# A change to a kernel

A Trainium2 kernel in raw Bass. Each change is traced through the code before it is run; then its result is given, and at the end why.

## The inputs

From the reference program:

~~~python
kernel_name = 'mk_conv_preact_d2_conv_nchw384_r2_e15f68'
~~~

The reference program's inputs, by name, type and shape:

~~~text
x: float32 [16, 192, 32, 32]
L0_conv_in_proj_w: float32 [844, 192]
L0_conv_conv_w: float32 [448, 1, 3, 3]
L0_conv_conv_b: float32 [448]
L0_conv_dt_bias: float32 [12]
L0_conv_A_log: float32 [12]
L0_conv_D: float32 [12]
L0_conv_norm_w: float32 [384]
L0_conv_norm_b: float32 [384]
L0_conv_out_proj_w: float32 [192, 384]
L1_conv_W_proj: float32 [416, 192]
L1_conv_b_proj: float32 [416]
L1_conv_A_log: float32 [192, 16]
L1_conv_D: float32 [192]
L1_conv_dt_bias: float32 [192]
L1_conv_W_out: float32 [192, 192]
L1_conv_b_out: float32 [192]
~~~

## The kernel

This version passes the check below. Parts that the changes do not touch are left out, as marked.

~~~python
from contextlib import ExitStack
import concourse.bass as bass
from concourse import mybir
ALU = mybir.AluOpType
ACT = mybir.ActivationFunctionType
F32 = mybir.dt.float32
BF16 = mybir.dt.bfloat16
AX_X = mybir.AxisListType.X
P = 128
B, C, H, W = 16, 192, 32, 32
L = H * W
Q = 128
NCH = L // Q
CB_ = C - P
GROUP = 6
GEPS = 1e-5
LEPS = 1e-5
DI = 384
NS = 32
NH = 12
HD = 32
XM = DI // P
CONVD = DI + 2 * NS
PROJ0 = 2 * DI + 2 * NS + NH
ZD = DI + NH
HPB = 4
NRB = NH // HPB
MASKED = -1e30
S1 = 16
PROJ1 = 2 * C + 2 * S1
BLK = 32
SG = P // BLK
NG = S1 // SG
NB = C // BLK
WB = P // BLK
HALF = L // 2
# ... lines 37 to 43 stand in the diff
CONV_ORDER = (0, 3, 1, 2)
CONV_AT = (3, 5, 7, 10)
IM_AT = (2, 3, 4, 7)
IM_FILLS = (2, 6, 4, 9)
CONV_BANKS = ((6, 7), (4, 5), (6, 7), (4, 5))
BC_CONV = 1
PW = W + 1
TAPW = 6
IML = (H + 2) * PW + 1
IMB = (H // 2 + 2) * PW + 1
STAGE = IML + 2
BSTAGE = IMB + 2
SSD_AT = 13
SSD_LAST = 9
PRE_AT = SSD_AT + 2 * (NCH - 1) + SSD_LAST
P1_AT = (4, 4, 5, 7, 7, 8, 9, 10)
EARLY_AT = 41
END_AT = (38, 10)
END_STEPS = 4
COL_DB, COL_D, COL_BC = C, 2 * P, 2 * C
WCOLS = 2 * C + 2 * S1
PIECE = (0, 2)
MID = 1
P1_TILES = (("dA", 0), ("BC", 0), ("xA", 0), ("xdB", 0), ("xdB", 1), ("dA", 1), ("xA", 1), ("BC", 1))
K_BC, K_XA, K_MID, K_D2, K_X2 = 2, 3, 5, 6, 7
K_ALL = len(P1_TILES)
BC_STORE_AT, MID_STORE_AT, LAST_STORE_AT = 5, 6, 8
OUT_AT = 19
SLOTS_DU, DRING, WRING, HRING, CRING = 4, 3, 2, 3, 6
LEAD = 3
BATCH = 2
BATCHES = UNITS // BATCH
HALF_BATCHES = HU // BATCH
WIDE = NG * WB
WIDE_BATCHES = WIDE // BATCH
def unit(i):
    p = i % HU
    if p < WIDE:
        return p // WB, p % WB
    return (p - WIDE) // (NB - WB), WB + (p - WIDE) % (NB - WB)
def last_of_group(i0, g):
# ... lines 85 to 94 stand in the diff
FIRST_USE = [min(i for i in range(UNITS) if block_load(i) == j) for j in range(LOADS)]
LAST_USE = [max(i for i in range(UNITS) if block_load(i) == j) for j in range(LOADS)]
class Signal:
    def __init__(self, sem, per_image):
        self.sem, self.per_image = sem, per_image
    def at(self, n, k):
        return n * self.per_image + k
class Steps:
    def __init__(self, eng, raised, n):
        self.eng, self.raised, self.n, self.done = eng, raised, n, 0
    def __call__(self, ins):
        self.done += 1
        ins.then_inc(self.raised.sem, 1)
        self.eng.wait_ge(self.raised.sem, self.raised.at(self.n, self.done))
def build(nc, scratch, x_d, inw_d, cw_d, cb_d, dtb_d, alog0_d, d0_d, nw_d, nb_d, outw_d,
          wp_d, bp_d, alog1_d, d1_d, dtb1_d, wo_d, bo_d, out_d):
    with ExitStack() as ctx:
        def sb(name, shape, dt=F32):
            return ctx.enter_context(nc.sbuf_tensor(name, shape, dt))
        def sem(name):
            return ctx.enter_context(nc.semaphore(name))
        def sig(name, per_image):
            return Signal(sem(name), per_image)
        bank = [ctx.enter_context(nc.psum_tensor(f"bank{i}", [P, 512], F32)) for i in range(8)]
        B_GATE, B_OUT, B_YSUM = 0, 1, 2
        B_XY, B_CBT, B_STATE = 3, 4, 5
        B_LAST = ((6, 7), (0, 1))
        FILL_BANKS = (3, 4, 5)
        B_CSUM = 3
        ROW_BANKS = (6, 6, 7)
        P1_BANKS = (3, 4, 5, 6, 7, 3, 5, 6)
        ident = sb("ident", [P, P])
# ... lines 127 to 189 left out
        at = [0]
# ... lines 191 to 199 left out
        im = [ssd[:, o:o + 2 * IML].rearrange("p (k d) -> p k d", d=IML) for o in (6 * HALF, 0)]
        imb = ssd[:, 6 * HALF + 2 * IML:6 * HALF + 2 * IML + 2 * IMB].rearrange("p (k d) -> p k d", d=IMB)
        x1a = [sb(f"x1a{p}", [P, L]) for p in range(2)]
        x1b = [sb(f"x1b{p}", [CB_, L]) for p in range(2)]
        xcm = sb("xcm", [P, 3, HALF])
        bcrep = sb("bcrep", [P, NG, 2, HALF])
        delta = sb("delta", [P, 3, HALF])
        u1 = sb("u1", [P, 3, HALF])
        durep = sb("durep", [P, SLOTS_DU, 2, HALF])
        dec = sb("dec", [P, DRING, HALF])
        def decay_of(i):
            return dec[:, DECAY_HOME[i] - 8, :] if DECAY_HOME[i] >= 8 else bank[DECAY_HOME[i]][:, :]
        wr = sb("wr", [P, WRING, HALF])
        bcm = ssd[0:2 * S1, 12 * HALF:14 * HALF].rearrange("p (h t) -> p h t", h=2)
        kept = scratch.rearrange("a w c l -> a (w c l)").rearrange("a (h c k t) -> a h c k t", h=2, c=C, k=2)
        bc_d = nc.dram_tensor("bc_rows", (2, S1, 2, HALF), F32, kind="Internal").ap()
        hst = sb("hst", [P, HRING, HALF])
        carry = sb("carry", [P, HU])
        hc = sb("hc", [P, CRING, HALF])
        cwr = hc[:, 0, 0:8 * 9].rearrange("p (b t) -> p b t", t=9)
        eye = hc[:, 1, 0:BLK]
        y1a = sb("y1a", [P, HALF])
        y1b = sb("y1b", [P, HALF])
        attv = ssd[:, 0:2 * NH * Q]
        sp_e = attv[:, 0:3 * HALF].rearrange("p (c d) -> p c d", d=HALF)
        sp_l = attv[:, 3 * HALF:6 * HALF].rearrange("p (c d) -> p c d", d=HALF)
# ... lines 226 to 258 left out
        row_ps = sig("row_ps", NCH * NRB)
        row_exp = sig("row_exp", NCH * NRB)
# ... lines 261 to 276 left out
        gated = sig("gated", NCH)
        o0_ps = sig("o0_ps", NCH)
        x1_ready = sig("x1_ready", 2 * NCH)
# ... lines 280 to 292 left out
        w_made = sig("w_made", UNITS)
        decay_ready = sig("decay_ready", UNITS)
        scanned = sig("scanned", UNITS)
        carried = sig("carried", HU)
        hc_ready = sig("hc_ready", UNITS)
        y_sum_ps = sig("y_sum_ps", BATCHES)
        y1_copied = sig("y1_copied", 4)
        x1_ps = sig("x1_ps", 4)
        o1_ps = sig("o1_ps", 4)
# ... lines 302 to 362 left out
        def _(sp):
# ... lines 364 to 410 left out
            assert n[0] == NLOADS, n
# ... lines 412 to 422 left out
            def read_block(j, par):
                hf, k = divmod(j, NB)
                src = kept[par, hf, k * BLK:(k + 1) * BLK, :, :].rearrange("d k t -> d (k t)").unsqueeze(1)
                dst = durep[:, j % SLOTS_DU, :, :].rearrange("p k t -> p (k t)")
                sp.dma_start(dst, bc(src, [BLK, SG, 2 * HALF])).then_inc(du_read[j % SLOTS_DU].sem, 16)
            def read_rows(hf, g):
                src = bc_d[hf, SG * g:SG * (g + 1), :, :].rearrange("n w t -> n (w t)").unsqueeze(0)
                dst = bcrep[:, g, :, :].rearrange("p w t -> p (w t)")
                sp.dma_start(dst, bc(src, [BLK, SG, 2 * HALF])).then_inc(bc_read[g].sem, 16)
            def reads(b, s, par, prev):
                if s == 0:
                    sp.wait_ge(kept_first.sem, kept_first.at(b, 16 * 2))
                    read_block(0, par)
                    read_block(1, par)
                    sp.wait_ge(kept_bc.sem, kept_bc.at(b, 16 * 2))
                    read_rows(0, 0)
                if s == 1:
                    if prev:
                        sp.wait_ge(scanned.sem, scanned.at(b - 1, LAST_USE[LOADS - 2] + 1))
                    read_block(2, par)
                    read_rows(0, 1)
                if s == 2:
                    if prev:
                        sp.wait_ge(scanned.sem, scanned.at(b - 1, LAST_USE[LOADS - 1] + 1))
                    read_block(3, par)
                    if prev:
                        sp.wait_ge(hc_ready.sem, hc_ready.at(b - 1, last_of_group(HU, 2) + 1))
                    read_rows(0, 2)
                if s == 3:
                    if prev:
                        sp.wait_ge(hc_ready.sem, hc_ready.at(b - 1, last_of_group(HU, 3) + 1))
                    read_rows(0, 3)
                for j in range(SLOTS_DU, LOADS):
                    free = LAST_USE[j - SLOTS_DU]
                    if s == free + LEAD:
                        sp.wait_ge(scanned.sem, scanned.at(b, free + 1))
                        read_block(j, par)
                for g in range(NG):
                    free = last_of_group(0, g)
                    if s == free + LEAD + 1:
                        sp.wait_ge(hc_ready.sem, hc_ready.at(b, free + 1))
                        read_rows(1, g)
            def shifted_copies(n, u, scan):
                m = CONV_ORDER[u]
                sp.wait_ge(fill_copied.sem, fill_copied.at(n, IM_FILLS[u]))
                if m == 1 and scan:
                    sp.wait_ge(delta_ready.sem, delta_ready.at(n - 1, 3))
                if m == 2:
                    sp.wait_ge(conv_ps.sem, conv_ps.at(n, 1))
                src, dst, w, slot = (stage[m % 2], im[m % 2], IML, m % 2) if m < XM else (bcst, imb, IMB, 2)
                for q in range(2):
                    for x in range(2):
                        for k in range(2):
# ... lines 476 to 482 stand in the diff
                        sp.dma_start(out_d[b - 1, P:C, :], x1b[1 - par][:, :]).then_inc(stored.sem, 16)
                    if scan:
                        for at, piece, kept in ((MID_STORE_AT, MID, kept_mid), (LAST_STORE_AT, 2, kept_second)):
                            if s == at:
                                sp.wait_ge(delta_ready.sem, delta_ready.at(b, piece + 1))
                                keep(par, 0, delta, piece, kept)
                                sp.wait_ge(u1_later.sem, u1_later.at(b, piece))
                                keep(par, 1, u1, piece, kept)
# ... lines 491 to 497 stand in the diff
                    if first:
                        for u, at in enumerate(IM_AT):
                            if s == at:
                                shifted_copies(b + 1, u, scan)
                if first:
                    sp.wait_ge(u1_first.sem, u1_first.at(b + 1, 1))
                    keep(1 - par, 1, u1, 0, kept_first)
                    if scan:
                        sp.wait_ge(hc_ready.sem, hc_ready.at(b, last_of_group(HU, 0) + 1))
                    keep(1 - par, 0, delta, 0, kept_first)
                    sp.wait_ge(p1_copied.sem, p1_copied.at(b + 1, K_BC))
                    keep_rows(0)
            traffic(-1, 1, False, False, True, True)
            traffic(0, 0, True, False, True, True)
            with sp.Fori(0, (B - 4) // 2) as i:
                traffic(2 * i + 1, 1, True, True, True, True)
                traffic(2 * i + 2, 0, True, True, True, True)
            traffic(B - 3, 1, True, True, True, True)
            traffic(B - 2, 0, True, True, True, False)
            traffic(B - 1, 1, True, True, False, False)
            traffic(B, 0, False, True, False, False)
            sp.wait_ge(stored.sem, B * 32)
        @block.gpsimd
        def _(pool):
            done = [0]
            def made_before(ins):
                done[0] += 1
                ins.then_inc(s_pool, 1)
                pool.wait_ge(s_pool, done[0])
            made_before(nc.gpsimd.memset(wt1b[CB_:P, :], 0.0))
            made_before(nc.gpsimd.memset(wt0b[CB_:P, :], 0.0))
            made_before(nc.gpsimd.memset(xnb[CB_:P, :], 0.0))
# ... lines 530 to 558 left out
            nc.gpsimd.memset(carry[:, :], 0.0).then_inc(s_const, 1)
# ... lines 560 to 588 left out
                nc.gpsimd.tensor_tensor(lrs[:, c % 2:c % 2 + 1], lve[:, c % 2:c % 2 + 1], neghalf[:, 0:1],
                                        ALU.pow).then_inc(lrs_ready.sem, 1)
            def first_block(n, s):
                c = chunk_at(s, 1)
                if c >= 0:
                    if c < NCH - 1:
                        scaled_x(n, c)
                    else:
                        pool.wait_ge(xt_copied.sem, xt_copied.at(n, NCH))
                c = chunk_at(s, 2)
                if c >= 0:
                    plus_dx(n, c)
                c = chunk_at(s, 4)
                if c >= 0:
                    layer_rstd(n, c)
                if s == PRE_AT + 3:
                    group_rstd(n, 1)
            def second_half(n, s, par):
                for piece in (MID, 2):
                    if s == piece + 1:
                        pool.wait_ge(delta_ready.sem, delta_ready.at(n, piece + 1))
                        pool.wait_ge(p1_copied.sem, p1_copied.at(n, (K_MID, K_X2)[piece - 1]))
                        nc.gpsimd.tensor_tensor(u1[:, piece, :], delta[:, piece, :], xcm[:, piece, :], ALU.mult).then_inc(u1_later.sem, 1)
            def states_by_c(n, i, prev):
                hf, (g, k) = i // HU, unit(i)
                pool.wait_ge(scanned.sem, scanned.at(n, i + 1))
                if k == 0:
                    pool.wait_ge(bc_read[g].sem, bc_read[g].at(n, 16 * (hf + 1)))
                if i == last_of_group(0, 0):
                    pool.wait_ge(kept_bc.sem, kept_bc.at(n, 16 * 4))
                if i >= CRING or prev:
                    pool.wait_ge(y_sum_ps.sem, y_sum_ps.at(n, (i - CRING) // BATCH + 1))
# ... lines 621 to 632 stand in the diff
                        first_block(b + 1, s)
                    if more and s == EARLY_AT + 4:
                        group_rstd(b + 2, 0)
            group_rstd(0, 0)
            passes(pool, run)
        @block.scalar
        def _(act):
            nc.scalar.preload_act_table_set(EXP_LN)
            act.wait_ge(s_const, 2)
            for j, (_, n, kn, outs) in enumerate(jobs):
                act.wait_ge(s_wps, j + 1)
                for dst, s, w in outs:
                    src = bank[j % 8][0:kn, s:s + w]
                    nc.scalar.copy(dst, src).then_inc(s_wev, 1)
            act.wait_ge(s_wload, 16 * NLOADS)
            nc.scalar.activation(aneg0[:, :], aneg0[:, :], ACT.Exp).then_inc(s_wev, 1)
            nc.scalar.activation(aneg1[:, :], aneg1[:, :], ACT.Exp).then_inc(s_wev, 1)
            act.wait_ge(s_prep, PREPS)
            def staged(t, r0):
                return t[:, r0 * PW + 1:r0 * PW + 1 + 16 * PW].rearrange("p (r w) -> p r w", w=PW)[:, :, 0:W]
            def copy_conv(n, u):
                m = CONV_ORDER[u]
                act.wait_ge(conv_ps.sem, conv_ps.at(n, u + 1))
                for h in range(2):
                    t = slice(h * HALF, (h + 1) * HALF)
                    for q in range(2):
                        if m < XM:
                            r, r0 = slice(q * 64, q * 64 + 64), slice(h * 64, h * 64 + 64)
                            bias = cb if q == h else cbx
                            ins = nc.scalar.activation(xs[m][r, t], bank[CONV_BANKS[u][q]][r0, :], ACT.Silu, bias=bias[r0, m:m + 1])
                        else:
                            r = slice(64 * h + NS * q, 64 * h + NS * (q + 1))
# ... lines 665 to 668 left out
            def copy_fill(n, k):
                ps = bank[FILL_BANKS[k % 3]]
                act.wait_ge(fill_ps.sem, fill_ps.at(n, k + 1))
                if k == 6:
                    ins = nc.scalar.copy(dtx[:, :, :].rearrange("p c h -> p (c h)"), ps[:, 0:NCH * NH])
                elif k == 4:
                    ins = nc.scalar.copy(staged(bcst, 1), ps[:, :].rearrange("p (r w) -> p r w", w=W))
                elif k == 5:
                    r = 17 * PW + 1
                    nc.scalar.copy(bcst[0:64, r:r + W], ps[0:64, 0:W])
                    ins = nc.scalar.copy(bcst[64:P, 1:W + 1], ps[64:P, 0:W])
                else:
# ... lines 681 to 683 left out
                    ins = nc.scalar.copy(staged(stage[m % 2], 1 + 16 * h), ps[:, :].rearrange("p (r w) -> p r w", w=W))
                ins.then_inc(fill_copied.sem, 1)
            def exp_rows(n, c, r):
                act.wait_ge(row_ps.sem, row_ps.at(n, NRB * c + r + 1))
# ... lines 688 to 695 left out
                ins.then_inc(row_exp.sem, 1)
            def first_block(n, s, step, par, last, again):
# ... lines 698 to 730 left out
                if c >= 0:
# ... lines 732 to 737 left out
                    nc.scalar.copy(xtok[:, c % 2, :], bank[B_XY][:, :]).then_inc(xt_copied.sem, 1)
# ... lines 739 to 743 left out
            def copy_projected(n, k, last):
                act.wait_ge(p1_ps.sem, p1_ps.at(n, k + 1))
                if k == 0 and last:
                    act.wait_ge(kept_mid.sem, kept_mid.at(n - 1, 16 * 4))
                    act.wait_ge(kept_second.sem, kept_second.at(n - 1, 16 * 2))
                what, h = P1_TILES[k]
                ps = bank[P1_BANKS[k]]
                if what == "xdB":
                    rows_h = slice(h * CB_, (h + 1) * CB_)
                    nc.scalar.copy(xcm[rows_h, MID, :], ps[0:CB_, :])
                    nc.scalar.copy(delta[rows_h, MID, :], ps[CB_:P, :]).then_inc(p1_copied.sem, 1)
                elif what == "BC":
                    nc.scalar.copy(bcm[:, h, :], ps[0:2 * S1, :]).then_inc(p1_copied.sem, 1)
                else:
                    dst = {"dA": delta, "xA": xcm}[what][:, PIECE[h], :]
                    nc.scalar.copy(dst, ps[:, :]).then_inc(p1_copied.sem, 1)
            def softplus_parts(n, h, step):
                cc = slice(h, h + 1)
                act.wait_ge(p1_copied.sem, p1_copied.at(n, (1, K_MID, K_D2)[h]))
                act.wait_ge(y_ps.sem, y_ps.at(n, NCH))
                step(nc.scalar.activation(sp_e[:, cc, :], delta[:, cc, :], ACT.Abs))
                nc.scalar.activation(sp_e[:, cc, :], sp_e[:, cc, :], ACT.Exp, scale=-1.0).then_inc(spe_ready.sem, 1)
                act.wait_ge(spe_ready.sem, spe_ready.at(n, h + 1))
                nc.scalar.activation(sp_l[:, cc, :], sp_e[:, cc, :], ACT.Ln, bias=1.0).then_inc(spl_ready.sem, 1)
            def second_half(n, s, par, step):
                if s == 0:
                    softplus_parts(n, MID, step)
                if s == 1:
                    softplus_parts(n, 2, step)
            def decay(n, i, prev, first):
                (g, k), j = unit(i), block_load(i)
                if i == FIRST_USE[j]:
                    read = du_read[j % SLOTS_DU]
                    act.wait_ge(read.sem, read.at(n, 16 * (j // SLOTS_DU + 1)))
# ... lines 778 to 788 stand in the diff
            def copy_wide(n, hf):
                act.wait_ge(y_sum_ps.sem, y_sum_ps.at(n, HALF_BATCHES * hf + WIDE_BATCHES))
                nc.scalar.copy(y1a[:, :], bank[B_YSUM][:, :]).then_inc(y1_copied.sem, 1)
            def copy_rest(n, hf):
                r = slice(hf * CB_, (hf + 1) * CB_)
                act.wait_ge(y_sum_ps.sem, y_sum_ps.at(n, HALF_BATCHES * (hf + 1)))
                nc.scalar.copy(y1b[r, :], bank[B_YSUM][r, :]).then_inc(y1_copied.sem, 1)
            def finish(n, s, h, par):
                j = s - END_AT[h]
                t = slice(h * HALF, (h + 1) * HALF)
                if j == 1:
                    act.wait_ge(o1_ps.sem, o1_ps.at(n, 2 * h + 1))
                    nc.scalar.activation(x1a[par][:, t], bank[B_LAST[h][0]][:, :], ACT.Identity,
                                         bias=boc[:, 0:1]).then_inc(out_ready.sem, 1)
                if j == 3:
                    act.wait_ge(o1_ps.sem, o1_ps.at(n, 2 * h + 2))
                    nc.scalar.activation(x1b[par][:, t], bank[B_LAST[h][1]][0:CB_, :], ACT.Identity,
                                         bias=boc[0:CB_, 1:2]).then_inc(out_ready.sem, 1)
# ... lines 807 to 828 stand in the diff
                        finish(b - 1, s, 1, 1 - par)
                    if scan:
                        finish(b, s, 0, par)
                assert not first or step.done == ACT_STEPS, step.done
            passes(act, run)
        @block.vector
        def _(dve):
            dve.wait_ge(s_const, 2)
            nc.vector.tensor_reduce(sel[:, :], ident[:, :].rearrange("p (c n) -> p c n", n=SG), AX_X, ALU.add).then_inc(s_prep, 1)
            nc.vector.tensor_reduce(eye, ident[:, :].rearrange("p (g c) -> p c g", c=BLK), AX_X, ALU.add).then_inc(s_prep, 1)
            dve.wait_ge(s_wload, 16 * NLOADS)
            dve.wait_ge(s_prep, 2)
            wv = wcv[:, :, :].rearrange("p (f b) c -> p f b c", f=2)
            taps = [BLK, 24, BLK]
            for r in range(4):
                rows = slice(r * BLK, (r + 1) * BLK)
                for off, tap in ((0, r % 2), (1, 2)):
                    if off == 0 or r % 2:
                        w = cwr[rows, :, :].rearrange("p b t -> p (b t)")[:, tap::3]
                        nc.vector.tensor_tensor(wv[rows, off, :, :], bc(eye[rows, :].unsqueeze(1), taps),
                                                bc(w.unsqueeze(2), taps), ALU.mult).then_inc(s_prep, 1)
            dve.wait_ge(s_wev, copies[-1] + 2)
            nc.vector.tensor_scalar(diag1a[:, :], ident[:, :], d1c[:, 0:1], None, ALU.mult).then_inc(s_prep, 1)
            nc.vector.tensor_scalar(diag1b[:, :], ident[:, :], d1c[:, 1:2], None, ALU.mult).then_inc(s_prep, 1)
            nc.vector.tensor_scalar(aneg0[:, :], aneg0[:, :], -1.0, None, ALU.mult).then_inc(s_prep, 1)
            nc.vector.tensor_scalar(aneg1[:, :], aneg1[:, :], -1.0, None, ALU.mult).then_inc(s_prep, 1)
            dve.wait_ge(s_prep, PREPS)
            def channel_stats(t, k, n, h):
                return nc.vector.bn_stats(st[0:n, k, h, :], t[:, h * HALF:(h + 1) * HALF])
            def channel_moments():
                nc.vector.memset(spare[:, :], 0.0)
                nc.vector.bn_aggr(mv[:, 0, :], st[:, 0, :, :].rearrange("p a s -> p (a s)")).then_inc(stats_ready.sem, 1)
                nc.vector.bn_aggr(mv[0:CB_, 1, :], st[0:CB_, 1, :, :].rearrange("p a s -> p (a s)")).then_inc(stats_ready.sem, 1)
# ... lines 862 to 908 left out
            def attention(n, c):
                dve.wait_ge(row_exp.sem, row_exp.at(n, NRB * (c + 1)))
# ... lines 911 to 1002 left out
                d = delta[:, cc, :]
                softplus(d, sp_e[:, cc, :], sp_l[:, cc, :], u1[:, cc, :], d, step).then_inc(delta_ready.sem, 1)
            def inputs(n, i, prev):
                hf, (g, k), j = i // HU, unit(i), block_load(i)
                if i == FIRST_USE[j]:
                    read = du_read[j % SLOTS_DU]
                    dve.wait_ge(read.sem, read.at(n, 16 * (j // SLOTS_DU + 1)))
                if k == 0:
                    dve.wait_ge(bc_read[g].sem, bc_read[g].at(n, 16 * (hf + 1)))
                for free, store, kept_all in ((LAST_USE[0], kept_mid, 16 * 4), (LAST_USE[2], kept_second, 16 * 2)):
                    if i == free:
                        dve.wait_ge(store.sem, store.at(n, kept_all))
                if i >= WRING or prev:
                    dve.wait_ge(scanned.sem, scanned.at(n, i - WRING + 1))
                nc.vector.tensor_tensor(wr[:, i % WRING, :], durep[:, j % SLOTS_DU, 1, :], bcrep[:, g, 0, :],
                                        ALU.mult).then_inc(w_made.sem, 1)
            def scan_unit(n, i, prev):
                hf, g = i // HU, i % HU
                dve.wait_ge(decay_ready.sem, decay_ready.at(n, i + 1))
                dve.wait_ge(w_made.sem, w_made.at(n, i + 1))
                if i >= HRING or prev:
                    dve.wait_ge(hc_ready.sem, hc_ready.at(n, i - HRING + 1))
                    if HRING <= i < HU + HRING:
                        dve.wait_ge(carried.sem, carried.at(n, i - HRING + 1))
                if hf:
                    dve.wait_ge(carried.sem, carried.at(n, g + 1))
                nc.vector.tensor_tensor_scan(hst[:, i % HRING, :], decay_of(i), wr[:, i % WRING, :],
                                             carry[:, g:g + 1] if hf else 0.0, ALU.mult, ALU.add).then_inc(scanned.sem, 1)
            early = Steps(dve, dve_early_steps, 0)
            loaded_stats(0, early)
            group_deviation(0, 0, early)
            group_variance(0, 0)
            def run(b, par, scan, end, first, more):
# ... lines 1036 to 1051 stand in the diff
                    if first:
                        first_block_later(b + 1, s, step, 1 - par, end)
                    if more and s == EARLY_AT:
                        loaded_stats(b + 2, early)
                    if more and s == EARLY_AT + 2:
                        group_deviation(b + 2, 0, early)
                    if more and s == EARLY_AT + 3:
                        group_variance(b + 2, 0)
                assert not first or step.done == DVE_STEPS, step.done
            passes(dve, run)
        @block.tensor
        def _(pe):
            pe.wait_ge(s_const, 2)
            pe.wait_ge(s_wload, 16 * NLOADS)
            for j, (src, n, kn, outs) in enumerate(jobs):
                if j >= 8:
                    pe.wait_ge(s_wev, copies[j - 8])
                nc.tensor.transpose(bank[j % 8][0:kn, 0:n], src, ident[0:n, 0:n]).then_inc(s_wps, 1)
            pe.wait_ge(s_prep, PREPS)
            pe.wait_ge(s_wev, copies[-1])
            def mm(out, lhsT, rhs, start, stop):
                return nc.tensor.matmul(out, lhsT, rhs, start=start, stop=stop, skip_group_check=True)
            def group_sum(out, stats):
                for m in range(2):
                    mm(out[:, m:m + 1], ga[:, m * P:(m + 1) * P], stats[0], True, False)
                    ins = mm(out[:, m:m + 1], gb[:, m * P:(m + 1) * P], stats[1], False, True)
                return ins
            def group_means(n, g):
                pe.wait_ge(stats_ready.sem, stats_ready.at(n, 2 * g + 2))
                group_sum(bank[4 - g][:, 0:2], (mv[:, 0, 0:1], mv[:, 1, 0:1])).then_inc(gmean_ps.sem, 1)
            def group_variances(n, g):
                pe.wait_ge(gdev_ready.sem, gdev_ready.at(n, g + 1))
                group_sum(bank[4][:, 2:4], (gq[:, 0:1], gq[:, 1:2])).then_inc(gvar_ps.sem, 1)
            def fill(n, k):
# ... lines 1086 to 1096 left out
                elif k in (4, 5):
                    w0 = ZD + DI
                    for h, (t0, w) in enumerate(((0, HALF), (HALF, HALF)) if k == 4 else ((HALF, W), (HALF - W, W))):
# ... lines 1100 to 1102 left out
                else:
                    m, h = FILL_TILES[k]
                    w0 = ZD + m * P
                    t = slice(h * HALF, (h + 1) * HALF)
# ... lines 1107 to 1111 left out
            def conv(n, u):
# ... lines 1113 to 1116 left out
                elif u >= 2:
# ... lines 1118 to 1120 left out
                for y in range(3):
                    for off in range(2):
                        for h in range(2):
                            for q in range(2):
                                for k in range(2):
# ... lines 1126 to 1129 left out
                                    elif h == 0:
# ... lines 1131 to 1208 left out
            def first_block(n, s, again):
# ... lines 1210 to 1224 left out
                if c >= 0:
# ... lines 1226 to 1228 left out
                    if c >= 1:
                        pe.wait_ge(row_exp.sem, row_exp.at(n, NRB * c - 1))
# ... lines 1231 to 1239 left out
                if c >= 0:
                    if c >= 1:
                        from_state(n, c)
                    pe.wait_ge(row_exp.sem, row_exp.at(n, NRB * c + 1))
# ... lines 1244 to 1247 left out
                if c >= 0:
                    if c >= 1:
                        pe.wait_ge(row_exp.sem, row_exp.at(n, NRB * c))
# ... lines 1251 to 1264 left out
            def project(n, k):
# ... lines 1266 to 1268 left out
                t = slice(h * HALF, (h + 1) * HALF)
                mm(o[0:w, :], wt1a[:, c0:c0 + w], xna[:, t], True, False)
                mm(o[0:w, :], wt1b[:, c0:c0 + w], xnb[:, t], False, True).then_inc(p1_ps.sem, 1)
            def start_rest(n, hf):
                r = slice(hf * CB_, (hf + 1) * CB_)
                pe.wait_ge(y1_copied.sem, y1_copied.at(n, 2 * hf + 1))
                pe.wait_ge(p1_copied.sem, p1_copied.at(n, K_MID))
                mm(bank[B_YSUM][r, :], diag1b[:, r], xcm[:, MID, :], True, False)
            def sum_states(n, k, prev):
                hf, kk = k // HALF_BATCHES, k % HALF_BATCHES
                if kk == 0:
                    if hf or prev:
                        pe.wait_ge(y1_copied.sem, y1_copied.at(n, 2 * hf))
                    pe.wait_ge(p1_copied.sem, p1_copied.at(n, (K_XA, K_X2)[hf]))
                    mm(bank[B_YSUM][:, :], diag1a[:, :], xcm[:, PIECE[hf], :], True, False)
                pe.wait_ge(hc_ready.sem, hc_ready.at(n, BATCH * (k + 1)))
                for i in range(BATCH * k, BATCH * (k + 1)):
                    g, blk = unit(i)
                    r0 = BLK * blk if blk < WB else hf * CB_ + BLK * (blk - WB)
                    ins = mm(bank[B_YSUM][r0:r0 + BLK, :], sel[:, :], hc[:, i % CRING, :], False, g == NG - 1)
                ins.then_inc(y_sum_ps.sem, 1)
            def finish(n, s, h, par):
                j = s - END_AT[h]
                if not 0 <= j < END_STEPS:
                    return
                r = slice(h * CB_, (h + 1) * CB_)
                t = slice(h * HALF, (h + 1) * HALF)
                m, late = divmod(j, 2)
                w, x1 = (P, CB_)[m], (x1a, x1b)[m]
                c = slice(m * P, m * P + w)
                o = bank[B_LAST[h][m]][0:w, :]
                if not late:
                    mm(o, ident[0:w, 0:w], x1[par][:, t], True, False).then_inc(x1_ps.sem, 1)
                else:
                    pe.wait_ge(x1_ps.sem, x1_ps.at(n, 2 * h + m + 1))
# ... lines 1304 to 1322 stand in the diff
                        if s == SSD_AT + 5:
                            pe.wait_ge(out_ready.sem, out_ready.at(b - 1, 4))
                    if scan:
# ... lines 1326 to 1332 stand in the diff
                        finish(b, s, 0, par)
                    if more and s == EARLY_AT + 1:
                        pe.wait_ge(p1_copied.sem, p1_copied.at(b + 1, 2))
                        group_means(b + 2, 0)
                    if more and s == EARLY_AT + 2:
                        group_variances(b + 2, 0)
            group_means(0, 0)
            group_variances(0, 0)
            passes(pe, run)
EXP_LN = "natural_log_exp_and_others"
NLOADS = 65
PREPS = 12
DVE_STEPS = 35
DVE_EARLY_STEPS = 4
ACT_STEPS = 2
DVE_MID_STEPS = 6
ACT_MID_STEPS = 2
FILL_TILES = {0: (0, 0), 1: (0, 1), 2: (1, 0), 3: (1, 1), 7: (2, 0), 8: (2, 1)}
TINY = 1.1754944e-38
_INS = [("x", (B, C, L)), ("L0_conv_in_proj_w", (PROJ0, C)), ("L0_conv_conv_w", (CONVD, 9)),
        ("L0_conv_conv_b", (CONVD,)), ("L0_conv_dt_bias", (NH,)), ("L0_conv_A_log", (NH,)),
        ("L0_conv_D", (NH,)), ("L0_conv_norm_w", (DI,)), ("L0_conv_norm_b", (DI,)),
        ("L0_conv_out_proj_w", (C, DI)), ("L1_conv_W_proj", (PROJ1, C)), ("L1_conv_b_proj", (PROJ1,)),
        ("L1_conv_A_log", (C, S1)), ("L1_conv_D", (C,)), ("L1_conv_dt_bias", (C,)),
        ("L1_conv_W_out", (C, C)), ("L1_conv_b_out", (C,))]
def kernel(**inputs):
    import numpy as _np
    import concourse.bacc as _bacc
    from concourse import mybir as _mybir
    from concourse.bass_utils import run_bass_kernel_spmd as _run
    nc = _bacc.Bacc("TRN2", target_bir_lowering=False, num_devices=1)
    arrays, args = {}, []
    for name, shape in _INS:
        a = _np.ascontiguousarray(inputs[name]).reshape(shape)
# ... lines 1367 to 1373 left out
~~~

## The check

Each version is built for the chip and then run in the instruction-level simulator with its race detector on. The run must end, and the outputs must be finite and agree with the reference within bounds. A version can fail by a data race, a semaphore race, a deadlock, NaN or inf, wrong values, a read of memory that it has not written, or a refusal by the build. The simulator fills memory that was never written with NaN and refuses most reads of bytes that still belong to an earlier tile.

## Change 1, to the kernel above

~~~diff
--- before.py
+++ after.py
@@ -37,7 +37,10 @@
 CPH = HALF // Q
 HU = NG * NB
 UNITS = 2 * HU
-SLOTS = UNITS
+STEPS = 48
+UNITS_IN_STEP = [1, 1, 1, 1, 3, 1, 2, 1, 2, 1, 1, 2] + 28 * [1] + [0, 1, 0, 1, 0, 0, 1, 0]
+assert len(UNITS_IN_STEP) == STEPS and sum(UNITS_IN_STEP) == UNITS
+UNITS_AT = [range(sum(UNITS_IN_STEP[:s]), sum(UNITS_IN_STEP[:s + 1])) for s in range(STEPS)]
 FILLS = 9
 FILL_AT = (0, 0, 1, 1, 1, 1, 2, 2, 2)
 FILL_COPY_AT = (0, 0, 1, 1, 2, 2, 2, 3, 3)
@@ -85,10 +88,11 @@
     return i0 + WIDE + (NB - WB) * (g + 1) - 1
 def block_load(i):
     return i // HU * NB + unit(i)[1]
+FRONT_UNITS, ROW_UNITS, LAST_UNITS = 10, (36, 41), 43
 def decay_bank(i):
-    if i < 8 or i >= 38:
+    if i < FRONT_UNITS or i >= LAST_UNITS:
         return i % 2
-    return 6 + i % 2 if 31 <= i < 36 else None
+    return 6 + i % 2 if ROW_UNITS[0] <= i < ROW_UNITS[1] else None
 DECAY_HOME = [i % DRING + 8 if decay_bank(i) is None else decay_bank(i) for i in range(UNITS)]
 DECAY_BEFORE = [max((j for j in range(i - UNITS, i) if DECAY_HOME[j % UNITS] == DECAY_HOME[i])) for i in range(UNITS)]
 LOADS = 2 * NB
@@ -476,7 +480,7 @@
                             r, r0 = (2 * q + x) * BLK, (2 * q + k) * BLK
                             sp.dma_start(dst[r:r + BLK, k, :], src[r0:r0 + BLK, x:x + w]).then_inc(im_landed[slot].sem, 16)
             def traffic(b, par, scan, end, first, load_next):
-                for s in range(SLOTS):
+                for s in range(STEPS):
                     if end and s == OUT_AT:
                         sp.wait_ge(out_ready.sem, out_ready.at(b - 1, 4))
                         sp.dma_start(out_d[b - 1, 0:P, :], x1a[1 - par][:, :]).then_inc(stored.sem, 16)
@@ -491,7 +495,8 @@
                         if s == BC_STORE_AT:
                             sp.wait_ge(p1_copied.sem, p1_copied.at(b, K_ALL))
                             keep_rows(1)
-                        reads(b, s, par, end)
+                        for i in UNITS_AT[s]:
+                            reads(b, i, par, end)
                     if load_next and s == PRE_AT + 2:
                         sp.wait_ge(x1_ready.sem, x1_ready.at(b + 1, 2 * NCH))
                         load_x(b + 2)
@@ -621,12 +626,13 @@
                 nc.gpsimd.tensor_tensor(hc[:, i % CRING, :], hst[:, i % HRING, :], bcrep[:, g, 1, :],
                                         ALU.mult).then_inc(hc_ready.sem, 1)
             def run(b, par, scan, end, first, more):
-                for s in range(SLOTS if scan or first else 2):
-                    if s < 2:
-                        if end:
-                            states_by_c(b - 1, UNITS - 2 + s, False)
-                    elif scan:
-                        states_by_c(b, s - 2, end)
+                for s in range(STEPS if scan or first else 2):
+                    for i in UNITS_AT[s]:
+                        if i < 2:
+                            if end:
+                                states_by_c(b - 1, UNITS - 2 + i, False)
+                        elif scan:
+                            states_by_c(b, i - 2, end)
                     if scan:
                         second_half(b, s, par)
                     if first:
@@ -778,11 +784,11 @@
                 free = DECAY_BEFORE[i]
                 if free >= 0 or prev:
                     act.wait_ge(scanned.sem, scanned.at(n, free + 1))
-                if first and i == 31:
+                if first and i == ROW_UNITS[0]:
                     act.wait_ge(row_exp.sem, row_exp.at(n + 1, NRB * NCH))
-                if first and i == 38:
+                if first and i == LAST_UNITS:
                     act.wait_ge(gated.sem, gated.at(n + 1, NCH))
-                if first and i == 39:
+                if first and i == LAST_UNITS + 1:
                     act.wait_ge(x1_ready.sem, x1_ready.at(n + 1, 2 * NCH))
                 nc.scalar.activation(decay_of(i), durep[:, j % SLOTS_DU, 0, :], ACT.Exp,
                                      scale=aneg1[:, g * NB + k:g * NB + k + 1]).then_inc(decay_ready.sem, 1)
@@ -807,22 +813,24 @@
             def run(b, par, scan, end, first, more):
                 step = Steps(act, act_steps, b + 1)
                 mid_step = Steps(act, act_mid_steps, b)
-                for s in range(SLOTS if scan or first else END_AT[1] + END_STEPS):
+                for s in range(STEPS if scan or first else END_AT[1] + END_STEPS):
                     if scan:
-                        decay(b, s, end, first)
+                        for i in UNITS_AT[s]:
+                            decay(b, i, end, first)
                     if scan:
                         second_half(b, s, par, mid_step)
                     if first:
                         first_block(b + 1, s, step, 1 - par, scan, end)
                     if scan:
-                        if 2 <= s < HU + 2:
-                            act.wait_ge(scanned.sem, scanned.at(b, s - 1))
-                            nc.scalar.copy(carry[:, s - 2:s - 1], hst[:, (s - 2) % HRING, HALF - 1:HALF]).then_inc(carried.sem, 1)
-                        for hf in range(2):
-                            if s == hf * HU + BATCH * WIDE_BATCHES + 2:
-                                copy_wide(b, hf)
-                        if s == HU + 2:
-                            copy_rest(b, 0)
+                        for i in UNITS_AT[s]:
+                            if 2 <= i < HU + 2:
+                                act.wait_ge(scanned.sem, scanned.at(b, i - 1))
+                                nc.scalar.copy(carry[:, i - 2:i - 1], hst[:, (i - 2) % HRING, HALF - 1:HALF]).then_inc(carried.sem, 1)
+                            for hf in range(2):
+                                if i == hf * HU + BATCH * WIDE_BATCHES + 2:
+                                    copy_wide(b, hf)
+                            if i == HU + 2:
+                                copy_rest(b, 0)
                     if end:
                         if s == 2:
                             copy_rest(b - 1, 1)
@@ -1036,16 +1044,18 @@
                 step = Steps(dve, dve_steps, b + 1)
                 early = Steps(dve, dve_early_steps, b + 2)
                 mid_step = Steps(dve, dve_mid_steps, b)
-                for s in range(SLOTS if scan or first else END_AT[1] + END_STEPS):
+                for s in range(STEPS if scan or first else END_AT[1] + END_STEPS):
                     if first:
                         first_block_soon(b + 1, s, step, 1 - par, scan, end)
-                    if s == 0:
-                        if end:
-                            scan_unit(b - 1, UNITS - 1, False)
-                    elif scan:
-                        scan_unit(b, s - 1, end)
+                    for i in UNITS_AT[s]:
+                        if i == 0:
+                            if end:
+                                scan_unit(b - 1, UNITS - 1, False)
+                        elif scan:
+                            scan_unit(b, i - 1, end)
+                        if scan:
+                            inputs(b, i, end)
                     if scan:
-                        inputs(b, s, end)
                         for piece in (MID, 2):
                             if s == piece:
                                 softplus_piece(b, piece, mid_step)
@@ -1304,19 +1314,22 @@
                     pe.wait_ge(y1_copied.sem, y1_copied.at(n, 2 * (h + 1)))
                     mm(o, wo1a[:, c], y1a[:, :], False, False)
                     mm(o, wo1b[r, c], y1b[r, :], False, True).then_inc(o1_ps.sem, 1)
+            def sums(b, i, scan, end):
+                if i in (0, BATCH):
+                    if end:
+                        sum_states(b - 1, BATCHES - 2 + i // BATCH, False)
+                elif scan and i > 2 and (i - 2) % BATCH == 0:
+                    sum_states(b, (i - 2) // BATCH - 1, end)
+                for hf in range(2):
+                    if scan and i == hf * HU + WIDE + 3:
+                        start_rest(b, hf)
             def run(b, par, scan, end, first, more):
-                for s in range(SLOTS if scan or first else END_AT[1] + END_STEPS):
-                    if s in (0, BATCH):
-                        if end:
-                            sum_states(b - 1, BATCHES - 2 + s // BATCH, False)
-                    elif scan and s > 2 and (s - 2) % BATCH == 0:
-                        sum_states(b, (s - 2) // BATCH - 1, end)
-                    for hf in range(2):
-                        if scan and s == hf * HU + WIDE + 3:
-                            start_rest(b, hf)
+                for s in range(STEPS if scan or first else END_AT[1] + END_STEPS):
+                    for i in UNITS_AT[s]:
+                        sums(b, i, scan, end)
                     if end:
                         if scan and s == END_AT[1]:
-                            pe.wait_ge(scanned.sem, scanned.at(b, 8))
+                            pe.wait_ge(scanned.sem, scanned.at(b, FRONT_UNITS))
                         if not scan and s == END_AT[1]:
                             pe.wait_ge(scanned.sem, scanned.at(b - 1, UNITS))
                         finish(b - 1, s, 1, 1 - par)
@@ -1326,7 +1339,7 @@
                         if first and s == END_AT[0]:
                             pe.wait_ge(row_exp.sem, row_exp.at(b + 1, NRB * NCH))
                         if s == END_AT[0]:
-                            pe.wait_ge(scanned.sem, scanned.at(b, 36))
+                            pe.wait_ge(scanned.sem, scanned.at(b, ROW_UNITS[1]))
                     if first:
                         first_block(b + 1, s, end if scan else None)
                     if scan:
~~~

### Trace

**Step 1. The hunks in order.**
- Constants: `STEPS`, `UNITS_IN_STEP` and `UNITS_AT` replace `SLOTS`, so a step holds 0 to 3 units.
- `decay_bank`: front units i < 10, row units 36..40, last units i >= 43 (earlier 8, 31..35, 38). Touches banks 0, 1, 6, 7 and the `dec` ring.
- `traffic`: `reads` runs per unit (`durep`, `bcrep`).
- Pool `run`: `states_by_c` per unit (`hc`, `hc_ready`).
- `decay`: the three bank waits move to i == 36, 43 and 44.
- Scalar `run`: decays, carry copies, `copy_wide` and `copy_rest` per unit (`y1a`, `y1b`, bank 2).
- Vector `run`: `scan_unit` and `inputs` per unit.
- Tensor `run`: new `sums`; the `scanned` waits before `finish` become 10 and 41.

**Step 2. The step table.** HALF = 512, NB = 6, WB = 4, NG = 4, so HU = 24, UNITS = 48, WIDE = 16, WIDE_BATCHES = 8. The list has 12 + 28 + 8 = 48 entries and sums to 17 + 28 + 3 = 48, so the assert holds. Units by step: 0..3 in s0..s3; 4, 5, 6 in s4; 7 in s5; 8, 9 in s6; 10 in s7; 11, 12 in s8; 13 in s9; 14 in s10; 15, 16 in s11; 17 in s12; 18 in s13. From s12 to s39 the unit is s + 5. Then 45 is in s41, 46 in s43, 47 in s46.

**Step 3. Can the three-unit step s4 deadlock?** ACT issues decays 4, 5, 6 and only later the carry copies for units 2, 3, 4. Decay 6 goes to bank 0 and `DECAY_BEFORE` gives unit 4, so it waits for scanned 5. Scan 4 on the Vector engine wants decay_ready 5, hc_ready 2 and `carried.at(b, 2)`; the carries of units 0 and 1 are issued in s2 and s3. So scan 4 proceeds and decay 6 follows. Scan 5 wants carried 3, which is the carry of unit 2, issued in s4 after decay 6 and after ACT's `first_block`. That depends only on scan 4 on this chain. On the Tensor engine, `sums` at i = 4 and i = 6 need hc_ready 2 and 4, hence scans 0..3, all ahead of scan 5. No cycle shows in printed lines; parts of `first_block` are left out.

**Step 4. Later multi-unit steps.** s6: decay 9 waits for scan 7, which the Vector engine issues at i = 8 and which needs carried 5 (unit 4, s4). s8: units 11 and 12 go to `dec` slots last held by the previous image's 41 and 42. s11: scan 15 needs carried 13, unit 12, issued at i = 14 in s10. These waits all point backwards.

**Step 5. Row banks 6 and 7.** Unit 36 falls in s31, the same step where unit 31 fell earlier, so `row_exp.at(n + 1, NRB * NCH)` is met at the same place in ACT's own order. Units 36..40 end at s35; scan 40 is issued at i = 41, s36. The Tensor engine waits for `scanned.at(b, ROW_UNITS[1])` = 41 at s38 before `finish(b, s, 0, par)` writes banks 6 and 7. Closed by that wait.

**Step 6. Front banks 0 and 1.** Units 0..9 end in s6 and scan 9 is issued in s7. `scanned.at(b, FRONT_UNITS)` at s10 covers them before `finish(b - 1, s, 1, …)` writes `B_LAST[1]` = (0, 1). That side is ordered.

**Step 7. Last units in banks 0 and 1: does each wait still match its bank?** Before, i == 38 waited for `gated` and 38 % 2 = 0, `B_GATE`; i == 39 waited for `x1_ready` and 39 % 2 = 1, `B_OUT`. Now i == LAST_UNITS = 43 waits for `gated`, but 43 % 2 = 1, so the Exp writes bank 1. Unit 44 waits for `x1_ready` and writes bank 0. The parity has flipped. Unit 43's other waits are `du_read` and `scanned` of unit 9, its predecessor in bank 1. By the names, `B_OUT` is where the first block's output projection lands, after `gated`, and it is read out up to `x1_ready`. `gated` reaching NCH then says nothing of the last chunk's matmuls into bank 1 or of their readers. The lines that write and read `B_OUT` are left out, so this rests on the names and the old pairing. The Trainium skill's PSUM page says that two engines on one bank and quadrant at once collide, without hardware arbitration. A strong suspicion of an unordered access, first possible at b = 0, s38.

**Step 8. What else moved earlier against step-bound work?** `finish(b - 1, s, 1, …)` is still tied to steps 10..13, while `copy_wide(b, 0)` is tied to i == 0 * 24 + 2 * 8 + 2 = 18, formerly s18 and now s13. Both use `y1a`.

Tensor engine at s13, in order: `sums(b, 18)` calls `sum_states(b, 7)`, whose last matmul increments `y_sum_ps` to 8. Then `finish(b - 1, 13, 1)` has j = 3, so m = 1 and late = 1: it waits for x1_ps and y1_copied of b - 1, and issues `mm(o, wo1a[:, c], y1a[:, :], False, False)`, a read of `y1a` with the previous image's second half.

ACT at s13: decay 18, `first_block`, the carry copy, then `copy_wide(b, 0)`, which waits only for `y_sum_ps.at(n, 0 + 8)` and then writes `y1a`. The wait `o1_ps.at(n, 2 * h + 2)` that would show the read finished stands in `finish` at j == 3, called later in the same ACT step.

**Step 9. Does anything close this?** The increment to 8 comes from a matmul issued before the reading matmul, so it cannot cover that read. The last o1_ps count ACT has printed as awaited is 2 * 1 + 1 = 3, at s11, which covers the j = 1 matmuls only. Carry and decay waits are on `scanned`, from the Vector engine, which does not depend on `finish` j = 3 in the printed lines. Before the change, copy_wide came at s18, after ACT's wait for o1_ps 4 in s13. That order is lost. `y1a` is one buffer with no parity. So the write to `y1a` and the read of it are unordered for every b with scan and end, first at b = 1.

**Step 10. Neighbours.** `copy_rest(b, 0)` is at i = 26, s21, after `finish`, so `y1b` stays ordered. `copy_wide(b, 1)` is at i = 42, s37, before `finish(b, …, 0)` at s38. That function reads `y1a` for half 0 at s39 and s41. The left-hand call therefore overwrites half 0's value before its use. Checking against the old schedule: i = 42 lay at s42, after s41. So `finish(b, 39, 0)` reads second-half sums, and ACT's copy is gated by y_sum_ps 20, incremented by `sums(b, 42)` in s37, ahead of those matmuls. This is the same lost order, and it can also give wrong values.

**Step 11. Weighing.** The build-time assert passes and no deadlock appears in printed lines. The unit-43 bank swap is probable. The `y1a` write at i = 18 and i = 42, with no wait on the reading matmuls, follows from printed lines alone on every schedule. Wrong values would follow too, but the race detector runs during simulation and should report an unordered access before outputs are compared. The forecast is a data race.

Verdict before the run: it fails with a data race (chance of passing: 3 in 100).

### Result

The version failed with a data race.

~~~text
PsumBankConflict: PSUM bank conflict (core 0): Activation WRITE(bank1) and the earlier DVE READ(bank1) both use PSUM bank 1, partitions 0-31, and nothing orders them: the earlier instruction is DVE instruction #374 and engine Activation is only synchronized with DVE instructions through #369.
Prior Instruction I-7176 : DVE TensorTensor out=[dt.float32@x1b1_set+896:[[1024, 64], [1, 128]]] in=[dt.float32@bank1_set+128:[[512, 64], [1, 128]], dt.float32@xb_set+896:[[1024, 64], [1, 128]]] op=AluOpType.add  update:S[x1_ready]++1
Current Instruction I-3626 : ACT Activation wait:S[gated]>=16 out=[dt.float32@bank1_set:[[512, 128], [1, 512]]] in=[dt.float32@durep_set+3072:[[4096, 128], [1, 512]], 0, dt.float32@aneg1_set+11:[[24, 128], [1, 1]], 0] func=ActivationFunctionType.Exp  update:S[decay_ready]++1
~~~

## Trying a fix

Step 7 found it: Activation I-3626 is unit 43's Exp into bank 1, released by `gated` 16, while DVE #374 (I-7176) still reads bank 1 before `x1_ready`. Bank parity needs an even `LAST_UNITS`. Steps 8 and 10 name the `y1a` overwrites, mended too.

~~~diff
--- before.py
+++ after.py
@@ -89,5 +89,5 @@
 def block_load(i):
     return i // HU * NB + unit(i)[1]
-FRONT_UNITS, ROW_UNITS, LAST_UNITS = 10, (36, 41), 43
+FRONT_UNITS, ROW_UNITS, LAST_UNITS = 10, (36, 41), 44
 def decay_bank(i):
     if i < FRONT_UNITS or i >= LAST_UNITS:
@@ -827,7 +827,4 @@
                                 act.wait_ge(scanned.sem, scanned.at(b, i - 1))
                                 nc.scalar.copy(carry[:, i - 2:i - 1], hst[:, (i - 2) % HRING, HALF - 1:HALF]).then_inc(carried.sem, 1)
-                            for hf in range(2):
-                                if i == hf * HU + BATCH * WIDE_BATCHES + 2:
-                                    copy_wide(b, hf)
                             if i == HU + 2:
                                 copy_rest(b, 0)
@@ -838,4 +835,7 @@
                     if scan:
                         finish(b, s, 0, par)
+                        for hf in range(2):
+                            if s == END_AT[1 - hf] + END_STEPS - 1:
+                                copy_wide(b, hf)
                 assert not first or step.done == ACT_STEPS, step.done
             passes(act, run)
@@ -1319,9 +1319,12 @@
                     if end:
                         sum_states(b - 1, BATCHES - 2 + i // BATCH, False)
-                elif scan and i > 2 and (i - 2) % BATCH == 0:
+                elif scan and i == UNITS - 2:
+                    start_rest(b, 1)
+                    sum_states(b, BATCHES - 4, end)
+                    sum_states(b, BATCHES - 3, end)
+                elif scan and i > 2 and i != UNITS - 4 and (i - 2) % BATCH == 0:
                     sum_states(b, (i - 2) // BATCH - 1, end)
-                for hf in range(2):
-                    if scan and i == hf * HU + WIDE + 3:
-                        start_rest(b, hf)
+                if scan and i == WIDE + 3:
+                    start_rest(b, 0)
             def run(b, par, scan, end, first, more):
                 for s in range(STEPS if scan or first else END_AT[1] + END_STEPS):
~~~

Unit 43 moves to `dec`; units 44 and 45 pair bank 0 with `gated` and bank 1 with `x1_ready`. `copy_wide` follows ACT's last `o1_ps` wait, at s13 and s41. Batch 20 moves to s43 behind `start_rest`; Pool wants `y_sum_ps` 21 only for unit 46, in the next run, so no cycle appears. The risk is an order in left-out lines of `first_block` that relied on the moved waits, or another step-bound reuse. A pass is more likely than not. Chance of passing: 77 in 100.

The patched version passed the check.

The run confirms a clean check, but not each hunk alone, nor a chip, where it was not run. The patch cures the bank fault and reorders both `y1a` copies. Unit 43 gives up its bank for a `dec` slot, and `start_rest(b, 1)` and batch 20 give up their earlier places. "Pool wants `y_sum_ps` 21 only for unit 46" is false: unit 47 wants it too, also in the next run.

## Why change 1 failed

The rule comes from the code: `decay_bank` gives a last unit bank `i % 2`, while the two waits are tied to `LAST_UNITS` and `LAST_UNITS + 1`. What protected bank 1 before the change was the even threshold 38, which put each wait before its own bank.

A second rule concerns `y1a`, which has one buffer for both halves: its next writer must follow the tensor reads of the old value. Before the change, the unit number was the step number, so i = 18 came after the finish of s10 to s13, and i = 42 came after that of s38 to s41. No run shows this fault alone.

A chip could be harmed too. The Trainium skill's PSUM page says that two engines on one bank and quadrant at once raise `PSUM_COLLISION`, with wrong reads. Without overlap, an early Exp could still overwrite the sums before the add reads them. Not run.

The trace in hindsight. Step 7 decided it, and the run settles its doubt about bank 1; Step 11 ranked it only "probable". Step 7 is wrong that unit 43 waits for `du_read`: load 11 is first used by unit 41, so that wait stands there. The finding is unchanged.

Step 10's "This is the same lost order" is false. `start_rest(b, 1)`, at i = 43 in s38, waits for `y1_copied` 3, raised by `copy_wide(b, 1)`. The overwrite is thus ordered before the reads in s39 and s41: wrong values, no race. Step 11's "with no wait on the reading matmuls, follows" therefore supports a race only at i = 18. Even there its "on every schedule", like Step 9's "for every b with scan and end", is shown by printed lines only for the last image, b = B - 1. In the other images ACT's `first_block`, partly left out, runs in s13 before `copy_wide(b, 0)` and might hold a wait that orders the two.

The patched version mends both places. `copy_wide` follows `finish` in s13 and s41, and `start_rest(b, 1)` with batch 20 moves to i = 46, since the tensor engine would otherwise wait in s38 for a copy that needs its own matmuls of s41.

To carry over. When a threshold selects both a PSUM bank by parity and the unit that carries each bank's wait, recompute the parity of the new threshold and match every wait to the bank that it guards.
